# A change to a kernel

A Trainium2 kernel in raw Bass. Each change is traced through the code before it is run; then its result is given, and at the end why.

## The inputs

From the reference program:

~~~python
kernel_name = 'mk_seq_preln_d1_jaxref_r8_be3f04'
_drawn_inputs = setup_inputs
def setup_inputs(seed: int=0):
    np.random.seed(seed)
    _w = jnp.asarray
    def _L0_attn_setup():
        import jax, jax.numpy as jnp
        import numpy as np
        D_INNER, DT_RANK, D_STATE = (256, 64, 16)
        B_SZ, L = (2, 128)
        key = jax.random.key(seed)
        ks = jax.random.split(key, 4)
        x = jax.random.normal(ks[0], (B_SZ, L, D_INNER), dtype=jnp.float32)
        W_xproj = jax.random.normal(ks[1], (DT_RANK + 2 * D_STATE, D_INNER), dtype=jnp.float32) * (1.0 / np.sqrt(D_INNER))
        W_dt = jax.random.normal(ks[2], (D_INNER, DT_RANK), dtype=jnp.float32) * (1.0 / np.sqrt(DT_RANK))
        b_dt = jax.random.normal(ks[3], (D_INNER,), dtype=jnp.float32) * 0.01
        A_log = jnp.log(jnp.broadcast_to(jnp.arange(1, D_STATE + 1, dtype=jnp.float32), (D_INNER, D_STATE)))
        D = jnp.ones((D_INNER,), dtype=jnp.float32)
        return {'x': x, 'W_xproj': W_xproj, 'W_dt': W_dt, 'b_dt': b_dt, 'A_log': A_log, 'D': D}
    _L0_attn_in = _L0_attn_setup()
    def _L0_ffn_setup():
        import jax, jax.numpy as jnp
        import numpy as np
        B, S, D_IN, D_OUT, E = (4, 128, 256, 256, 32)
        MASK_DENSITY = 0.3
        THRESH = 0.5
        key = jax.random.key(seed)
        k_x, k_w, k_m, k_r = jax.random.split(key, 4)
        x = jax.random.normal(k_x, (B, S, D_IN), dtype=jnp.float32)
        bound = np.sqrt(1.0 / D_IN) * np.sqrt(3.0)
        weight = jax.random.uniform(k_w, (D_OUT, D_IN), minval=-bound, maxval=bound, dtype=jnp.float32)
        scale = jnp.ones((D_OUT,), dtype=jnp.float32)
        expert_masks = (jax.random.uniform(k_m, (E, D_OUT, D_IN)) < MASK_DENSITY).astype(jnp.float32)
        router_w = 0.01 * jax.random.normal(k_r, (E, D_IN), dtype=jnp.float32)
        return {'x': x, 'weight': weight, 'scale': scale, 'expert_masks': expert_masks, 'router_w': router_w}
    _L0_ffn_in = _L0_ffn_setup()
    _d = {'L0_attn_x': _L0_attn_in['x'], 'L0_attn_W_xproj': _L0_attn_in['W_xproj'], 'L0_attn_W_dt': _L0_attn_in['W_dt'], 'L0_attn_b_dt': _L0_attn_in['b_dt'], 'L0_attn_A_log': _L0_attn_in['A_log'], 'L0_attn_D': _L0_attn_in['D'], 'L0_ffn_weight': _L0_ffn_in['weight'], 'L0_ffn_scale': _L0_ffn_in['scale'], 'L0_ffn_expert_masks': _L0_ffn_in['expert_masks'], 'L0_ffn_router_w': _L0_ffn_in['router_w']}
    _x0 = _d['L0_attn_x']
    _d['L0_attn_x'] = jax.random.normal(jax.random.fold_in(jax.random.key(seed), 1), (2, 1024, 256), dtype=_x0.dtype)
    del _x0
    return _d
def setup_inputs(seed=0):
    import zlib
    import numpy as np
    out = dict(_drawn_inputs(seed))
    spreads = {'L0_attn_D': (1.0, 0.2), 'L0_ffn_scale': (1.0, 0.2)}
    factors = {'L0_attn_b_dt': 8.0}
    for name, (base, spread) in spreads.items():
        noise = np.random.default_rng([zlib.crc32(name.encode()), seed]).standard_normal(out[name].shape)
        drawn = base * np.exp(spread * noise) if base else spread * noise
        out[name] = jnp.asarray(drawn.astype(out[name].dtype))
    for name, factor in factors.items():
        out[name] = (out[name] * factor).astype(out[name].dtype)
    return out
~~~

## The kernel

This version passes the check below. Parts that the changes do not touch are left out, as marked.

~~~python
import concourse.bass as bass
from concourse import mybir
from contextlib import ExitStack
P = 128
B, L, D = 2, 1024, 256
R, N = 64, 16
E = 32
T = B * L
TB = T // P
LB = L // P
# ... lines 11 to 38 stand in the diff
        def sb(name, shape, dt=fp32):
            return ctx.enter_context(nc.sbuf_tensor(name, shape, dt))
        def sem(name):
            return ctx.enter_context(nc.semaphore(name))
        cst = sb("cst", [P, C_END])
        ident = cst[:, C_ID:C_ID + P]
        ident16 = sb("ident16", [P, P], fp16)
# ... lines 46 to 50 left out
        xn = sb("xn", [P, TB, D])
        xnT = sb("xnT", [P, DH, T])
        rows = sb("rows", [P, TB, ROW])
# ... lines 54 to 63 left out
        scale_bc = sb("scale_bc", [P, D])
# ... lines 65 to 73 left out
        bc3 = sb("bc3", [96, T], bf16)
        st = sb("st", [P, TB, 6])
        mv = sb("mv", [P, TB, 2])
        ve = sb("ve", [P, TB])
        lnv = sb("lnv", [P, TB])
        r0 = sb("r0", [P, TB])
        rr = sb("rr", [P, TB])
        rt = sb("rt", [P, TB])
# ... lines 82 to 89 stand in the diff
        route = cb[:, 2:4, :]
        mask_sb = sb("mask_sb", [P, 4, DH, D])
        mask_upper = mask_sb[:, :, :, :].bitcast(bf16).rearrange("p j h (i w) -> p j h i w", w=2)[:, :, :, :, 1]
        wT = sb("wT", [P, E, DH, D], fp16)
        flat = "p a l -> p (a l)"
        before = prod[:, :, :].rearrange(flat)
        wx_nat = before[0:96, 1024:1024 + D]
        wd_nat = before[:, 1536:1536 + DH * R].rearrange("p (h r) -> p h r", h=DH)
        early = wT[:, :, :, :].rearrange("p e h o -> p (e h o)").bitcast(fp32)
# ... lines 99 to 103 left out
        w_neg, w_pos = (early[:, n * HC:(n + 1) * HC].rearrange("p (h i) -> p h i", h=DH) for n in range(12, 14))
        after = dA[:, :, :].rearrange(flat)
# ... lines 106 to 133 stand in the diff
        w_ps = bank[:, 7, :]
        r_ps = bank[:, 6, :]
        delta_ps = r_ps
        rw_ps, rw_mid_ps = r_ps[:, 0:DH * E], r_ps[:, DH * E:2 * DH * E]
        mask_ps = w_ps[:, 0:DH * D // 2].bitcast(bf16)
        s_x = [sem(f"x_loaded{q}") for q in range(4)]
        s_cst = sem("constants_loaded")
        s_early = sem("early_weights_loaded")
# ... lines 142 to 149 stand in the diff
        s_wsb = sem("weights_evacuated")
        s_w2 = sem("second_layer_weights_evacuated")
# ... lines 152 to 156 left out
        s_rstd = sem("rstd_ready")
# ... lines 158 to 179 left out
        s_dve = sem("dve_step")
# ... lines 181 to 192 left out
        s_wm = sem("expert_weights_ready")
# ... lines 194 to 196 left out
        s_shift = sem("shift_ready")
# ... lines 198 to 200 left out
        s_lo = sem("low_parts_ready")
        s_lov = sem("low_parts_ready_from_vector")
# ... lines 203 to 229 stand in the diff
        lanes = slice(R, 96)
        PROMPT = 2
        LAG = 3
        POOLED = TB - 4
        Q4 = TB // 4
        x1_bank = (4, 5, 2, 3, 5, 2, 3, 0)
        logit_bank = (6, 7)
        upto_bank, rank_bank, te_bank = 6, 4, 7
        sign_ps = bank[:, 1, :]
        pool_turns = [k for k in range(TURNS) if k % N in POOL_STATES]
# ... lines 240 to 242 left out
        def b_buffer(k):
            half = of_pool[k] % 2
# ... lines 245 to 248 left out
        LOGITS_AT = {2 * N + 8 + t: t for t in range(LB)}
# ... lines 250 to 257 left out
        block = ctx.enter_context(nc.Block())
        @block.sync
        def _(sp):
# ... lines 261 to 263 left out
            sp.dma_start(rw_nat[:, :], router_w).then_inc(s_late, 16)
            sp.dma_start(dsk[:, :], d_skip.rearrange("(h p) -> p h", p=P),
                         allow_slow_non_contiguous=True).then_inc(s_late, 16)
            sp.dma_start(scale_bc[:, :], scale.partition_broadcast(P)).then_inc(s_late, 16)
            def write_bc(b):
                sp.wait_ge(s_low, LH * (b + 1))
                sp.dma_start(bc_rows[b, :, :], xd[lanes, :]).then_inc(s_dump, 16)
            def load_c(k):
                b, n = k // (DH * N), k % N
                if k >= RING:
                    sp.wait_ge(s_prod, k - RING + 1)
                if k % (DH * N) == 0:
                    sp.wait_ge(s_dump, 16 * (b + 1))
                sp.dma_start(cb[:, k % RING, :], bc_rows[b, N + n, :].partition_broadcast(P)).then_inc(s_c[k % RING], 16)
            def load_b(i):
                k = pool_turns[i]
                b, n = k // (DH * N), k % N
                if i >= 2:
                    sp.wait_ge(s_scan, pool_turns[i - 2] + 1)
# ... lines 283 to 290 stand in the diff
            if pool_turns:
                sp.wait_ge(s_xnps, 2 * DH * LH)
                load_b(0)
            load_c(2)
# ... lines 295 to 326 stand in the diff
            pool.tensor_scalar(w_pos[:, :, :], w_nat[:, :, :], 0.25, None, ALU.is_gt).then_inc(s_sign, 1)
            pool.wait_ge(s_sign, 2)
            pool.tensor_tensor(w_nat[:, :, :], w_pos[:, :, :], w_neg[:, :, :], ALU.subtract).then_inc(s_wq, 1)
            for dh in range(DH):
                pool.tensor_scalar(diag_d[:, dh, :], ident, dsk[:, dh:dh + 1], None, ALU.mult).then_inc(s_diag, 1)
            pool.wait_ge(s_rstd, 2)
            for t in range(POOLED, TB):
                pool.tensor_scalar(xn[:, t, :], x_sb[:, t, :], mv[:, t, 0:1], rstd[:, t:t + 1],
                                   ALU.subtract, ALU.mult).then_inc(s_xnpool, 1)
            def bx(k):
                i, b, dh = of_pool[k], k // (DH * N), k // N % DH
                pool.wait_ge(s_bload[i % 2], 16 * (i // 2 + 1))
                pool.wait_ge(s_u, 2 if k < N else 4 if k < 2 * N else 8)
                pool.tensor_tensor(b_buffer(k), b_buffer(k), u[:, dh, b * L:(b + 1) * L], ALU.mult).then_inc(s_gbx, 1)
# ... lines 341 to 347 left out
            def bc_subtract_high(c):
                pool.wait_ge(s_bchi, c + 1)
                pool.tensor_tensor(bc_rest[lanes, c, :], xd[lanes, c * HC:(c + 1) * HC], bc3[lanes, L + c * HC:L + (c + 1) * HC],
                                   ALU.subtract).then_inc(s_rest, 1)
                pool.wait_ge(s_rest, c + 1)
            def bc_subtract_middle(c):
                pool.wait_ge(s_bcmid, c + 1)
                pool.tensor_tensor(bc_low[lanes, c, :], bc_rest[lanes, c, :], bc_mid[lanes, c, :], ALU.subtract).then_inc(s_bclow, 1)
# ... lines 356 to 366 left out
            for q in range(Q4 // 2):
                pool.wait_ge(s_hi, q + 1)
# ... lines 369 to 376 stand in the diff
                if t % LB == 0:
                    pool.wait_ge(s_topw, t // LB + 1)
                if t >= LB and t % 4 == 0:
# ... lines 380 to 393 stand in the diff
            act.dma_start(wx_nat[:, :], w_xproj).then_inc(s_early, 16)
            act.dma_start(wd_nat[:, :, :], w_dt.rearrange("(h p) r -> p h r", p=P)).then_inc(s_early, 16)
# ... lines 396 to 399 left out
            def rstd_guess(n, blocks):
                act.wait_ge(s_ve, n)
                act.activation(lnv[:, blocks], ve[:, blocks], ACT.Ln).then_inc(s_lnv, 1)
                act.wait_ge(s_lnv, n)
                act.activation(r0[:, blocks], lnv[:, blocks], ACT.Exp, scale=-0.5).then_inc(s_r0, 1)
            def xnT_out(b, q, src):
                act.wait_ge(s_xnps, DH * LH * b + q + 1)
                dh, c = q % DH, q // DH
                act.activation(xnT[:, dh, b * L + c * HC:b * L + (c + 1) * HC], src, ACT.Copy).then_inc(s_xnsb, 1)
# ... lines 409 to 446 left out
            act.activation(a_exp[:, :, :], alog[:, :, :], ACT.Exp).then_inc(s_amul, 1)
            low_out(0, 0, bank[:, 4, :])
            rstd_guess(2, slice(LB, TB))
            low_out(0, 1, bank[:, 5, :])
            for m in range(2):
                soft_part(m, bank[:, m, :])
            for q in range(DH * LH):
                xnT_out(1, q, bank[:, xn_bank[q], :])
            def load_mask(e):
                act.dma_start(mask_sb[:, e % 4, :, :], masks[e:e + 1, :, :].rearrange("e (h p) i -> p (e h) i", p=P)
                              ).then_inc(s_mask[e % 4], 16)
            def mask_out(e):
# ... lines 459 to 466 stand in the diff
                if k in pool_turns:
                    to = b_ps[k % 2]
# ... lines 469 to 474 left out
                act.activation(to, delta[:, dh, b * L:(b + 1) * L], ACT.Exp, scale=a_neg[:, dh, n:n + 1]).then_inc(s_da, 1)
            def y_out(g, c=None):
                act.wait_ge(s_sum, N * (g + 1) if c is None else TURNS + c)
# ... lines 478 to 482 left out
            for k in range(TURNS):
# ... lines 484 to 508 left out
                if k == ROUTER_AT + 1:
                    act.wait_ge(s_wps, 2)
                    act.activation(rwT[:, :, :], rw_ps.rearrange("p (h e) -> p h e", h=DH), ACT.Copy).then_inc(s_w2, 1)
                    act.activation(rw_part[:, :, :], rw_ps.rearrange("p (h e) -> p h e", h=DH), ACT.Copy,
                                   scale=-1.0 / D).then_inc(s_w2, 1)
# ... lines 514 to 519 left out
            act.activation(ident16[:, :], ident, ACT.Copy).then_inc(s_cast, 1)
            act.activation(tri_bf[:, :], cst[:, C_TRI:C_TRI + P], ACT.Copy).then_inc(s_cast, 1)
            act.activation(ones_bf[:, :], cst[:, C_ONE:C_ONE + P], ACT.Copy).then_inc(s_cast, 1)
            def x1_out(r):
                act.wait_ge(s_yps, r + 1)
# ... lines 525 to 531 stand in the diff
            def exp_of(half):
                t = slice(half * LB, (half + 1) * LB)
                act.wait_ge(s_diffs, half + 1)
                act.activation(ex[:, t, :], diff[:, t, :], ACT.Exp).then_inc(s_ex, 1)
            act.wait_ge(s_bx, of_dve[TURNS])
            if pool_turns:
                act.wait_ge(s_gbx, len(pool_turns))
            for r in range(4):
                x1_out(r)
# ... lines 541 to 581 stand in the diff
            def then_next(ins):
                step[0] += 1
                ins.then_inc(s_dve, 1)
                dve.wait_ge(s_dve, step[0])
            def norm_stats(blocks, src=x_sb, between=None):
                for t in range(blocks.start, blocks.stop):
                    if x_wait and t % 4 == 0:
                        dve.wait_ge(s_x[t // 4], 16)
                    last = dve.bn_stats(st[:, t, :], src[:, t, :])
# ... lines 591 to 593 left out
                for t in range(blocks.start, blocks.stop):
                    last = dve.bn_aggr(mv[:, t, :], st[:, t, :])
                then_next(last)
                dve.tensor_scalar(ve[:, blocks], mv[:, blocks, 1], EPS, None, ALU.add).then_inc(s_ve, 1)
# ... lines 598 to 609 left out
            def bc_parts():
                half = [slice(c * HC, (c + 1) * HC) for c in range(LH)]
# ... lines 612 to 670 left out
            for k in range(TURNS):
                if k % N == 0 and k:
                    dve.wait_ge(s_u, 4 if k == N else 8)
# ... lines 674 to 681 left out
            def stats(half, first):
                for t in range(half * LB + first * 4, half * LB + first * 4 + 4):
                    if t % 2 == 0:
                        dve.wait_ge(s_x1, t // 2 + 1)
                    last = dve.bn_stats(st[:, t, :], x1[:, t, :])
                if first == 0:
                    return
                then_next(last)
                for t in range(half * LB, half * LB + LB):
                    last = dve.bn_aggr(mv[:, t, :], st[:, t, :])
# ... lines 692 to 698 stand in the diff
                then_next(dve.tensor_tensor(rt[:, blocks], rr[:, blocks], ve[:, blocks], ALU.mult))
# ... lines 700 to 707 stand in the diff
                logits = bank[:, logit_bank[half], 0:LB * E].rearrange("p (t e) -> p t e", e=E)
                dve.wait_ge(s_logit, half + 1)
                then_next(dve.tensor_reduce(mx[:, t], logits, AX.X, ALU.max))
                dve.tensor_tensor(diff[:, t, :], logits, mx[:, t].unsqueeze(2).to_broadcast([P, LB, E]), ALU.subtract).then_inc(s_diff, 1)
            def one_hot(half):
                t = slice(half * LB, (half + 1) * LB)
                dve.wait_ge(s_diff, half + 1)
                then_next(dve.scalar_tensor_tensor(cand[:, t, :], diff[:, t, :], 0.0, from_end, ALU.is_equal, ALU.mult))
                then_next(dve.tensor_reduce(first[:, t], cand[:, t, :], AX.X, ALU.max))
                dve.tensor_tensor(oh[:, t, :], from_end, first[:, t].unsqueeze(2).to_broadcast([P, LB, E]), ALU.is_equal).then_inc(s_oh, 1)
            def scaled(half):
                t = slice(half * LB, (half + 1) * LB)
                dve.tensor_tensor(diff[:, t, :], diff[:, t, :], rstd[:, t].unsqueeze(2).to_broadcast([P, LB, E]),
                                  ALU.mult).then_inc(s_diffs, 1)
            def weights(half):
# ... lines 723 to 771 stand in the diff
            for e in range(0, E, 8):
# ... lines 773 to 801 stand in the diff
            pe.wait_ge(s_cst, 16)
            pe.wait_ge(s_early, 16 * EARLY)
            for dh in range(DH):
                pe.transpose(wx_ps[:, 96 * dh:96 * dh + 96], wx_nat[:, dh * P:(dh + 1) * P], ident[0:96, 0:96])
            for dh in range(DH):
                mm = pe.transpose(wd_ps[:, dh * P:(dh + 1) * P], wd_nat[:, dh, :], ident)
            mm.then_inc(s_wps, 1)
            def turn_xn(b, q, dst):
                dh, c = q % DH, q // DH
                for t in range(4):
                    blk = b * LB + 4 * c + t
                    if blk < POOLED:
                        pe.wait_ge(s_xn, blk + 1)
                    else:
                        pe.wait_ge(s_xnpool, blk - POOLED + 1)
                    mm = pe.transpose(dst[:, t * P:(t + 1) * P], xn[:, blk, dh * P:(dh + 1) * P], ident)
                mm.then_inc(s_xnps, 1)
            def project(b, c, dst):
                cols = slice(b * L + c * HC, b * L + (c + 1) * HC)
                pe.wait_ge(s_xnsb, DH * LH * b + DH * (c + 1))
                for dh in range(DH):
                    mm = pe.matmul(dst[0:96, :], wxT[:, dh, :], xnT[:, dh, cols], start=(dh == 0), stop=(dh == DH - 1))
# ... lines 824 to 850 left out
            def b_rows(k):
# ... lines 852 to 854 left out
                for c in range(LH):
                    cols = slice(b * L + c * HC, b * L + (c + 1) * HC)
                    mm = pe.matmul(b_ps[k % 2][:, c * HC:(c + 1) * HC], pick[:, n:n + 1].to_broadcast([96, P]),
                                   bc3[:, cols], start=True, stop=True)
                mm.then_inc(s_bready, 1)
            def turn_signs(dst):
                for ic in range(DH):
                    for oc in range(DH):
                        mm = pe.transpose(dst[:, ic * D + oc * P:ic * D + (oc + 1) * P],
                                          w_nat[:, oc, ic * P:(ic + 1) * P], ident)
                mm.then_inc(s_wps, 1)
            def turn_mask(e, j, times):
                pe.wait_ge(s_mask[j], times)
                pe.wait_ge(s_wt, e)
                for ic in range(DH):
                    for oc in range(DH):
                        mm = pe.transpose(mask_ps[:, ic * D + oc * P:ic * D + (oc + 1) * P],
# ... lines 872 to 900 left out
            for k in range(TURNS):
# ... lines 902 to 915 left out
                if k == ROUTER_AT:
                    pe.wait_ge(s_dsb, B * DH * LH - 2)
                    pe.wait_ge(s_u, B * DH * LH)
                    for dh in range(DH):
                        mm = pe.transpose(rw_ps[:, E * dh:E * dh + E], rw_nat[:, dh * P:(dh + 1) * P], ident[0:E, 0:E])
                    mm.then_inc(s_wps, 1)
                if k == CENTRE_AT:
                    pe.wait_ge(s_w2, 2)
                    for dh in range(DH):
                        here = rw_mid_ps[:, E * dh:E * dh + E]
                        pe.matmul(here, ident, rwT[:, dh, :], start=True, stop=False)
                        pe.matmul(here, cst[:, C_ONE:C_ONE + P], rw_part[:, 0, :], start=False, stop=False)
                        mm = pe.matmul(here, cst[:, C_ONE:C_ONE + P], rw_part[:, 1, :], start=False, stop=True)
# ... lines 929 to 933 left out
                if k in LOGITS_AT:
                    pe.wait_ge(s_w2, 4)
                    for dh in range(DH):
                        mm = logits(0, LOGITS_AT[k], dh, first=(dh == 0))
# ... lines 938 to 945 left out
            def turn_x1(r):
                for t in range(2):
                    for dh in range(DH):
                        blk = 2 * r + t
                        mm = pe.transpose(bank[:, x1_bank[r], t * D + dh * P:t * D + (dh + 1) * P],
# ... lines 951 to 961 left out
            for c in range(LH):
                pe.wait_ge(s_yT, GROUPS + c)
                for t in range(4 * c, 4 * c + 4):
                    mm = logits(1, t, 1, first=False)
            mm.then_inc(s_logit, 1)
# ... lines 967 to 970 left out
            def keep_clock(n, dst):
                for _ in range(n):
                    pe.matmul(dst, ident16[:, :], wT[:, 0, :, :].rearrange("p h o -> p (h o)"), start=True, stop=True)
            pe.wait_ge(s_oh, 2)
            pe.wait_ge(s_cast, 3)
            oh_f = oh[:, :, :].rearrange("p t e -> p (t e)")
# ... lines 977 to 1027 stand in the diff
    import numpy as np
    c = np.zeros((P, C_END), np.float32)
    c[:, C_ID:C_ID + P] = np.eye(P)
# ... lines 1031 to 1037 stand in the diff
def kernel(**inputs):
    import numpy as _np
# ... lines 1040 to 1052 left out
~~~

## The check

Each version is built for the chip and then run in the instruction-level simulator with its race detector on. The run must end, and the outputs must be finite and agree with the reference within bounds. A version can fail by a data race, a semaphore race, a deadlock, NaN or inf, wrong values, a read of memory that it has not written, or a refusal by the build. The simulator fills memory that was never written with NaN and refuses most reads of bytes that still belong to an earlier tile.

## Change 1, to the kernel above

~~~diff
--- before.py
+++ after.py
@@ -11,28 +11,22 @@
 DH = D // P
 HC = 512
 LH = L // HC
-M = 64
-TILES = 64
-SLOTS = TILES * M
-BLOCKS = SLOTS // P
-QUADS = TILES // 4
-LOADS = QUADS // 2
-ROW = 2 * D + 2
+PIECES = TB + E - 1
+ROW = 2 * D + 1
 RING = 4
 POOL_STATES = (2, 5, 8, 11, 14)
 GROUPS = B * DH
 TURNS = GROUPS * N
 MASK_FROM = N + 4
-SPAN = 2 * D + 2 - D
-SKIP = 2 * T
+SPAN = D + 1
 EPS = 1e-5
-C_ID, C_TRI, C_ONE, C_RE, C_TILE, C_GO, C_TOK, C_END = 0, 128, 256, 384, 416, 480, 992, 1008
+C_ID, C_TRI, C_ONE, C_RE, C_NUM, C_BLK, C_GO, C_TOK, C_PIECE, C_END = 0, 128, 256, 384, 416, 448, 464, 976, 992, 1040
 def selective_scan_then_routed_ternary_ffn(nc, x, w_xproj, w_dt, b_dt, a_log, d_skip,
                                            weight, scale, masks, router_w, consts, out):
     fp32, fp16, bf16 = mybir.dt.float32, mybir.dt.float16, mybir.dt.bfloat16
     i32 = mybir.dt.int32
     ALU, ACT, AX = mybir.AluOpType, mybir.ActivationFunctionType, mybir.AxisListType
-    xs = nc.dram_tensor("sorted_tokens", (SLOTS, ROW), fp32, kind="Internal").ap()
+    xs = nc.dram_tensor("sorted_tokens", (T, ROW), fp32, kind="Internal").ap()
     bc_rows = nc.dram_tensor("bc_rows", (B, 2 * N, L), fp32, kind="Internal").ap()
     ctx = ExitStack()
     with ctx:
@@ -82,8 +76,8 @@
         rstd = sb("rstd", [P, TB])
         shift = sb("shift", [P, TB])
         dA = sb("dA", [P, RING, L])
-        xs_sb = sb("xs_sb", [P, 4, 4, ROW])
-        h_and_prod = xs_sb[:, :, :, :].rearrange("p s t c -> p (s t c)")
+        xs_sb = sb("xs_sb", [P, TB, ROW])
+        h_and_prod = xs_sb[:, :, :].rearrange("p t c -> p (t c)")
         h = h_and_prod[:, 0:RING * L].rearrange("p (a l) -> p a l", a=RING)
         prod = h_and_prod[:, RING * L:2 * RING * L].rearrange("p (a l) -> p a l", a=RING)
         cb = sb("cb", [P, RING, L])
@@ -106,28 +100,28 @@
         diff, ex, cand, where = (after[:, n * TB * E:(n + 1) * TB * E].rearrange("p (t e) -> p t e", t=TB)
                                  for n in range(4))
         upto = cand.rearrange("p t e -> p (t e)")
-        past = after[0:TILES, 4 * TB * E:4 * TB * E + E]
-        xsT = xn[:, :, :].rearrange("p t d -> p (t d)")[:, 0:2 * 2 * 4 * 3 * M // 2].bitcast(fp16).rearrange(
-            "p (j b q t) -> p j b q t", j=2, b=2, q=4)
-        xsT_tiles = xsT.rearrange("p j b q (s t) -> p j (b q) s t", t=M)
-        y_sb = cb[:, 0:2, :].rearrange("p j (q t d) -> p (j q) t d", t=2, d=D)
+        past = after[0:PIECES, 4 * TB * E:4 * TB * E + E]
+        at_piece = after[:, 4 * TB * E + E:4 * TB * E + E + PIECES * TB].rearrange("p (s t) -> p s t", t=TB)
+        AT = 4 * TB * E + E + PIECES * TB
+        vertex_0, vertex, of_piece = after[:, AT:AT + TB], after[:, AT + TB:AT + 2 * TB], after[:, AT + 2 * TB:AT + 2 * TB + PIECES]
+        xsT = xn[:, :, :].rearrange("p t d -> p (t d)").bitcast(fp16).rearrange("p (b q t) -> p b q t", b=TB, q=4)
         high_low = rows[:, :, 0:D].bitcast(fp16)
         x1 = rows[:, :, SPAN:SPAN + D]
-        top_w, token = rows[:, :, SPAN - 2], rows[:, :, SPAN - 1]
+        token = rows[:, :, SPAN - 1].bitcast(i32)
+        top_w = sb("top_w", [P, TB])
+        weighted = sb("weighted", [P, TB])
         mx = sb("mx", [P, TB])
         se = sb("se", [P, TB])
         spare = route[:, 1, L // 2:L]
         first = sb("first", [P, TB])
         oh = spare[:, 0:TB * E // 2].bitcast(bf16).rearrange("p (t e) -> p t e", t=TB)
-        cnt, cnt_t, ntile, incl, base = (spare[:, TB * E // 2 + n * E:TB * E // 2 + (n + 1) * E] for n in range(5))
-        cnt, cnt_t = cnt.bitcast(i32), cnt_t.bitcast(i32)
+        off_i, blk_i, turn_at, incl, base = (spare[:, TB * E // 2 + n * E:TB * E // 2 + (n + 1) * E] for n in range(5))
+        off_i, blk_i = off_i.bitcast(i32), blk_i.bitcast(i32)
         pos_f = sb("pos_f", [P, TB])
         pos = sb("pos", [P, TB], i32)
-        te_f = route[0:TILES, 0, L // 2:L // 2 + 1]
-        te = sb("te", [1, TILES], i32)
-        no_token = sb("no_token", [P, 8])
-        to_token = sb("to_token", [P, 8], i32)
-        zero = wT[:, E - 4:E, :, :].rearrange("p e h o -> p (e h o)").bitcast(fp32)[:, 0:ROW]
+        te_f = route[0:PIECES, 0, L // 2:L // 2 + 1]
+        pieces = sb("pieces", [1, 2 * PIECES], i32)
+        last_piece = sb("last_piece", [1, TB], i32)
         bank = ctx.enter_context(nc.psum_tensor("bank", [P, 8, HC], fp32))
         yacc = bank[:, 0:2, :].rearrange("p c n -> p (c n)")
         b_ps = [bank[:, 4 - 2 * n:6 - 2 * n, :].rearrange("p c n -> p (c n)") for n in range(2)]
@@ -142,8 +136,6 @@
         s_alog = sem("a_log_loaded")
         s_late = sem("late_weights_loaded")
         s_mask = [sem(f"mask_loaded{j}") for j in range(4)]
-        s_zero = sem("zeros_ready")
-        s_zeroed = sem("sorted_zeroed")
         s_cast = sem("constants_cast")
         s_wq = sem("ternary_ready")
         s_wps = sem("weights_transposed")
@@ -203,27 +195,23 @@
         s_logit = sem("logits_ready")
         s_diff = sem("diff_ready")
         s_diffs = sem("scaled_diff_ready")
-        s_tcol = sem("tile_experts_in_a_column")
-        s_trow = sem("tile_experts_in_a_row")
+        s_tcol = sem("piece_experts_in_a_column")
+        s_trow = sem("piece_experts_in_a_row")
         s_ex = sem("exp_ready")
         s_oh = sem("onehot_ready")
         s_inblk = sem("ranks_in_expert_ready")
         s_rank = sem("ranks_ready")
         s_pos = sem("positions_ready")
-        s_te = sem("tile_experts_ready")
+        s_te = sem("pieces_ready")
         s_scat = sem("scattered")
-        s_xs = [sem(f"sorted_loaded{j}") for j in range(4)]
-        s_xs0 = sem("first_quad_loaded")
-        s_tps = sem("quad_transposed")
-        s_tsb = sem("quad_evacuated")
-        s_mm = sem("quad_multiplied")
-        s_none = sem("no_token_found")
-        s_to = sem("to_token_ready")
-        s_ysb = sem("tiles_scaled")
-        s_fin = sem("block_finished")
-        s_out = [sem(f"quad_sent{f}") for f in range(4)]
-        s_pad = sem("padding_zeroed")
-        s_topw = sem("softmax_weights_ready")
+        s_xs = [sem(f"sorted_block_loaded{b}") for b in range(TB)]
+        s_tps = sem("block_transposed")
+        s_tsb = sem("block_evacuated")
+        s_mm = sem("piece_multiplied")
+        s_scaled = sem("pieces_scaled")
+        s_acc = sem("piece_added")
+        s_out = sem("blocks_sent")
+        s_topw = sem("tokens_ready")
         x_v = x.rearrange("b (t p) d -> p b t d", p=P)
         out_v = out.rearrange("b l d -> (b l) d")
         EARLY, LATE = 3, 4
@@ -283,8 +271,6 @@
                 if k >= masks_done:
                     sp.wait_ge(s_mps, E - 2 + 2 * (i % 2))
                 sp.dma_start(b_buffer(k), bc_rows[b, n, :].partition_broadcast(P)).then_inc(s_bload[i % 2], 16)
-            def write_zeros(blk):
-                sp.dma_start(xs[blk * P:(blk + 1) * P, :], zero).then_inc(s_zeroed, 16)
             write_bc(0)
             load_c(0)
             load_c(1)
@@ -295,32 +281,19 @@
             load_c(3)
             if pool_turns:
                 load_b(1)
-            sp.wait_ge(s_zero, 1)
             for k in range(TURNS):
                 for i in range(2, len(pool_turns)):
                     if k == max(pool_turns[i - 2], masks_done - 2 + 2 * (i % 2) if pool_turns[i] >= masks_done else 0):
                         load_b(i)
                 if k + RING < TURNS:
                     load_c(k + RING)
-                if k < N:
-                    write_zeros(2 * k)
-                    write_zeros(2 * k + 1)
                 if k == N - 4:
                     write_bc(1)
-            xs_v = xs.rearrange("(g t p) c -> g p t c", t=4, p=P)
             sp.wait_ge(s_scat, 16 * TB)
-            for g in range(LOADS):
-                if g >= 4:
-                    sp.wait_ge(s_tps, 2 * g - 6)
-                    sp.wait_ge(s_fin, 4 * g - 12)
-                if g == 0:
-                    sp.dma_start(xs_sb[:, 0, 0:2, :], xs_v[0, :, 0:2, :]).then_inc(s_xs0, 16)
-                    sp.dma_start(xs_sb[:, 0, 2:4, :], xs_v[0, :, 2:4, :]).then_inc(s_xs[0], 16)
-                else:
-                    sp.dma_start(xs_sb[:, g % 4, :, :], xs_v[g]).then_inc(s_xs[g % 4], 16)
+            for b in range(TB):
+                sp.dma_start(xs_sb[:, b, :], xs[b * P:(b + 1) * P, :]).then_inc(s_xs[b], 16)
         @block.gpsimd
         def _(pool):
-            pool.memset(zero, 0.0).then_inc(s_zero, 1)
             pool.wait_ge(s_late, 16 * LATE)
             pool.wait_ge(s_cst, 16)
             pool.tensor_scalar(w_neg[:, :, :], w_nat[:, :, :], -0.25, None, ALU.is_lt).then_inc(s_sign, 1)
@@ -369,8 +342,6 @@
                 pool.tensor_tensor(high_low[:, 4 * q:4 * q + 4, D:2 * D], xn[:, 4 * q:4 * q + 4, :],
                                    high_low[:, 4 * q:4 * q + 4, 0:D], ALU.subtract).then_inc(s_lo, 1)
             pool.wait_ge(s_lo, Q4 // 2)
-            pool.memset(xsT_tiles[:, :, :, 1, :].rearrange("p j a t -> p (j a) t"), 0.0).then_inc(s_pad, 1)
-            pool.wait_ge(s_zeroed, 16 * BLOCKS)
             for t in range(TB):
                 if t == 0 or t == PROMPT:
                     pool.wait_ge(s_pos, 1 if t == 0 else 2)
@@ -380,14 +351,15 @@
                     pool.wait_ge(s_lov, t // 4 - Q4 // 2 + 1)
                 pool.indirect_dma_start(xs, bass.IndirectOffsetOnAxis(ap=pos[:, t:t + 1], axis=0),
                                         rows[:, t, :], None).then_inc(s_scat, 16)
-            for q in range(QUADS):
-                f = q % 4
-                for blk in range(2):
-                    pool.wait_ge(s_fin, q * 2 + (blk + 1))
-                    pool.indirect_dma_start(out_v, bass.IndirectOffsetOnAxis(ap=to_token[:, 2 * f + blk:2 * f + blk + 1], axis=0),
-                                            y_sb[:, f, blk, :], None, bounds_check=T - 1, oob_is_err=False).then_inc(s_out[f], 16)
-            for f in range(4):
-                pool.wait_ge(s_out[f], 32 * (QUADS // 4))
+            pool.wait_ge(s_te, 1)
+            for b in range(TB):
+                last = pool.value_load(last_piece[0:1, b:b + 1], min_val=1, max_val=PIECES)
+                pool.wait_ge(s_xs[b], 16)
+                pool.wait_ge(s_acc, last)
+                here = xs_sb[:, b, :]
+                pool.indirect_dma_start(out_v, bass.IndirectOffsetOnAxis(ap=here[:, SPAN - 1:SPAN].bitcast(i32), axis=0),
+                                        here[:, SPAN:SPAN + D], None).then_inc(s_out, 16)
+            pool.wait_ge(s_out, 16 * TB)
         @block.scalar
         def _(act):
             act.dma_start(cst[:, :], consts).then_inc(s_cst, 16)
@@ -459,8 +431,6 @@
                 act.wait_ge(s_mps, e + 1)
                 if e + 4 < E:
                     load_mask(e + 4)
-                if e == E - 4:
-                    act.wait_ge(s_zeroed, 16 * BLOCKS)
                 act.activation(wT[:, e, :, :].rearrange("p h o -> p (h o)"), mask_ps, ACT.Copy).then_inc(s_wt, 1)
             def decay(k):
                 b, dh, n = k // (DH * N), k // N % DH, k % N
@@ -525,7 +495,7 @@
                 act.activation(x1[:, 2 * r:2 * r + 2, :], bank[:, x1_bank[r], :].rearrange("p (t d) -> p t d", d=D),
                                ACT.Copy).then_inc(s_x1, 1)
             def apply(t):
-                act.activation(xn[:, t, :], x1[:, t, :], ACT.Identity, scale=rstd[:, t:t + 1],
+                act.activation(xn[:, t, :], x1[:, t, :], ACT.Identity, scale=weighted[:, t:t + 1],
                                bias=shift[:, t:t + 1]).then_inc(s_xn2, 1)
             def high_part(q):
                 act.activation(high_low[:, 4 * q:4 * q + 4, 0:D], xn[:, 4 * q:4 * q + 4, :], ACT.Copy).then_inc(s_hi, 1)
@@ -541,41 +511,35 @@
             for c in range(LH):
                 y_out(GROUPS - 1, c)
             rstd_guess(3, slice(0, LB))
+            x1_out(4)
+            x1_out(5)
+            exp_of(0)
+            x1_out(6)
+            x1_out(7)
             act.wait_ge(s_shift, 1)
             act.wait_ge(s_logit, 1)
             for t in range(4):
                 apply(t)
             act.wait_ge(s_xn2, 4)
             high_part(0)
-            exp_of(0)
             for t in range(4, 8):
                 apply(t)
             act.wait_ge(s_xn2, 8)
             high_part(1)
-            for r in range(4, 8):
-                x1_out(r)
             rstd_guess(4, slice(LB, TB))
+            exp_of(1)
             act.wait_ge(s_shift, 2)
             act.wait_ge(s_logit, 2)
             for t in range(8, 12):
                 apply(t)
             act.wait_ge(s_xn2, 12)
             high_part(2)
-            exp_of(1)
             act.wait_ge(s_xn2v, 4)
             high_part(3)
-            def quad_out(q, j, head=False):
-                act.wait_ge(s_tps, q + 1)
-                if not head:
-                    act.wait_ge(s_mm, q - 1)
-                act.activation(xsT_tiles[:, j, :, 0::2, :], bank[:, j, :].bitcast(fp16).rearrange("p (a s t) -> p a s t", s=2, t=M),
+            for b in range(TB):
+                act.wait_ge(s_tps, b + 1)
+                act.activation(xsT[:, b, :, :].rearrange("p q t -> p (q t)"), bank[:, b % 2, :].bitcast(fp16)[:, 0:4 * P],
                                ACT.Copy).then_inc(s_tsb, 1)
-            act.wait_ge(s_pad, 1)
-            quad_out(0, 0, head=True)
-            quad_out(1, 1, head=True)
-            with act.Fori(1, QUADS // 2) as i:
-                for j in range(2):
-                    quad_out(i * 2 + j, j)
         @block.vector
         def _(dve):
             step = [0]
@@ -692,7 +656,7 @@
                 then_next(last)
                 blocks = slice(half * LB, half * LB + LB)
                 dve.tensor_scalar(ve[:, blocks], mv[:, blocks, 1], EPS, None, ALU.add).then_inc(s_ve, 1)
-            def rstd_and_shift(half):
+            def rstd_of(half):
                 blocks = slice(half * LB, half * LB + LB)
                 dve.wait_ge(s_r0, half + 3)
                 then_next(dve.tensor_tensor(rr[:, blocks], r0[:, blocks], r0[:, blocks], ALU.mult))
@@ -700,8 +664,6 @@
                 then_next(dve.tensor_scalar(rr[:, blocks], rt[:, blocks], -0.5, 1.5, ALU.mult, ALU.add))
                 dve.tensor_tensor(rstd[:, blocks], rr[:, blocks], r0[:, blocks], ALU.mult).then_inc(s_rstd, 1)
                 dve.wait_ge(s_rstd, half + 3)
-                dve.scalar_tensor_tensor(shift[:, blocks], mv[:, blocks, 0], -1.0, rstd[:, blocks],
-                                         ALU.mult, ALU.mult).then_inc(s_shift, 1)
             from_end = cst[:, C_RE:C_RE + E].unsqueeze(1).to_broadcast([P, LB, E])
             def largest(half):
                 t = slice(half * LB, (half + 1) * LB)
@@ -723,49 +685,64 @@
                 t = slice(half * LB, (half + 1) * LB)
                 dve.wait_ge(s_ex, half + 1)
                 then_next(dve.tensor_reduce(se[:, t], ex[:, t, :], AX.X, ALU.add))
-                dve.reciprocal(top_w[:, t], se[:, t])
-                dve.tensor_copy(token[:, t], cst[:, C_TOK + half * LB:C_TOK + (half + 1) * LB]).then_inc(s_topw, 1)
+                then_next(dve.reciprocal(top_w[:, t], se[:, t]))
+                then_next(dve.tensor_tensor(weighted[:, t], rstd[:, t], top_w[:, t], ALU.mult))
+                dve.scalar_tensor_tensor(shift[:, t], mv[:, t, 0], -1.0, weighted[:, t], ALU.mult, ALU.mult).then_inc(s_shift, 1)
+                dve.tensor_scalar(token[:, t], cst[:, C_TOK + half * LB:C_TOK + (half + 1) * LB], -1.0, None, ALU.add).then_inc(s_topw, 1)
             stats(0, 0)
             stats(0, 1)
             largest(0)
-            rstd_and_shift(0)
+            rstd_of(0)
+            scaled(0)
             one_hot(0)
+            weights(0)
             largest(1)
             one_hot(1)
-            scaled(0)
-            weights(0)
+            stats(1, 0)
             dve.wait_ge(s_rank, 1)
             then_next(dve.tensor_tensor_scan(upto[:, :], cst[:, C_GO:C_GO + E * TB], bank[:, upto_bank, :], 0.0, ALU.mult, ALU.add))
-            then_next(dve.tensor_scalar(cnt[:, :], upto[:, TB - 1::TB], float(M - 1), None, ALU.add))
             dve.tensor_tensor(where[:, :, :], bank[:, rank_bank, :].rearrange("p (t e) -> p t e", e=E),
                               upto[:, :].rearrange("p (e t) -> p t e", e=E), ALU.add).then_inc(s_inblk, 1)
-            then_next(dve.tensor_scalar(cnt_t[:, :], cnt[:, :], M.bit_length() - 1, None, ALU.arith_shift_right))
-            then_next(dve.tensor_copy(ntile[:, :], cnt_t[:, :]))
-            then_next(dve.tensor_tensor_scan(incl[:, :], cst[:, C_ONE:C_ONE + E], ntile[:, :], 0.0, ALU.mult, ALU.add))
-            then_next(dve.tensor_tensor(base[:, :], incl[:, :], ntile[:, :], ALU.subtract))
+            then_next(dve.tensor_tensor_scan(incl[:, :], cst[:, C_ONE:C_ONE + E], upto[:, TB - 1::TB], 0.0, ALU.mult, ALU.add))
+            then_next(dve.tensor_tensor(base[:, :], incl[:, :], upto[:, TB - 1::TB], ALU.subtract))
             dve.wait_ge(s_inblk, 1)
             for t in (slice(0, PROMPT), slice(PROMPT, TB)):
-                then_next(dve.scalar_tensor_tensor(where[:, t, :], base[:, :].unsqueeze(1).to_broadcast([P, t.stop - t.start, E]),
-                                                   float(M), where[:, t, :], ALU.mult, ALU.add))
+                then_next(dve.tensor_tensor(where[:, t, :], base[:, :].unsqueeze(1).to_broadcast([P, t.stop - t.start, E]),
+                                            where[:, t, :], ALU.add))
                 then_next(dve.tensor_tensor(where[:, t, :], where[:, t, :], oh[:, t, :], ALU.mult))
                 then_next(dve.tensor_reduce(pos_f[:, t], where[:, t, :], AX.X, ALU.add))
                 dve.tensor_copy(pos[:, t], pos_f[:, t]).then_inc(s_pos, 1)
-            then_next(dve.tensor_scalar(past, incl[0:TILES, :], cst[0:TILES, C_TOK:C_TOK + 1], None, ALU.is_lt))
-            dve.tensor_reduce(te_f, past, AX.X, ALU.add).then_inc(s_tcol, 1)
-            stats(1, 0)
             stats(1, 1)
-            dve.wait_ge(s_trow, 1)
-            dve.tensor_scalar(te[:, :], bank[0:1, te_bank, 0:TILES], float(E - 1), None, ALU.min).then_inc(s_te, 1)
-            rstd_and_shift(1)
+            rstd_of(1)
             scaled(1)
+            weights(1)
             for t in range(TB - 4, TB):
-                dve.tensor_scalar(xn[:, t, :], x1[:, t, :], mv[:, t, 0:1], rstd[:, t:t + 1],
+                dve.tensor_scalar(xn[:, t, :], x1[:, t, :], mv[:, t, 0:1], weighted[:, t:t + 1],
                                   ALU.subtract, ALU.mult).then_inc(s_xn2v, 1)
-            weights(1)
             for q in range(Q4 // 2, Q4):
                 dve.wait_ge(s_hi, q + 1)
                 dve.tensor_tensor(high_low[:, 4 * q:4 * q + 4, D:2 * D], xn[:, 4 * q:4 * q + 4, :],
                                   high_low[:, 4 * q:4 * q + 4, 0:D], ALU.subtract).then_inc(s_lov, 1)
+            def tables():
+                then_next(dve.tensor_copy(off_i[:, :], base[:, :]))
+                then_next(dve.tensor_scalar(blk_i[:, :], off_i[:, :], P.bit_length() - 1, None, ALU.arith_shift_right))
+                then_next(dve.scalar_tensor_tensor(turn_at[:, :], blk_i[:, :], float(TB - 1), cst[:, C_NUM:C_NUM + E], ALU.min, ALU.add))
+                then_next(dve.tensor_scalar(past, turn_at[0:PIECES, :], cst[0:PIECES, C_TOK:C_TOK + 1], None, ALU.is_le))
+                dve.tensor_reduce(te_f, past, AX.X, ALU.add).then_inc(s_tcol, 1)
+                then_next(dve.tensor_tensor(where[:, :, :], base[:, :].unsqueeze(1).to_broadcast([P, TB, E]),
+                                            cst[:, C_TOK:C_TOK + TB].unsqueeze(2).to_broadcast([P, TB, E]), ALU.is_lt))
+                then_next(dve.tensor_reduce(vertex_0, where[:, :, :], AX.X, ALU.add))
+                dve.tensor_tensor(vertex, vertex_0, cst[:, C_BLK:C_BLK + TB], ALU.add).then_inc(s_tcol, 1)
+                dve.wait_ge(s_tcol, 2)
+                then_next(dve.tensor_tensor(at_piece[:, :, :], vertex.unsqueeze(1).to_broadcast([P, PIECES, TB]),
+                                            cst[:, C_PIECE:C_PIECE + PIECES].unsqueeze(2).to_broadcast([P, PIECES, TB]), ALU.is_equal))
+                then_next(dve.tensor_reduce(of_piece, at_piece[:, :, :], AX.X, ALU.add))
+                dve.wait_ge(s_trow, 1)
+                dve.tensor_scalar(pieces[:, 0::2], bank[0:1, te_bank, 0:PIECES], -1.0, float(E - 1), ALU.add, ALU.min)
+                dve.scalar_tensor_tensor(pieces[:, 1::2], bank[0:1, te_bank, 0:PIECES], -1.0, cst[0:1, C_PIECE:C_PIECE + PIECES],
+                                         ALU.mult, ALU.add)
+                dve.tensor_scalar(last_piece[:, :], bank[0:1, te_bank, 64:64 + TB], 1.0, float(PIECES), ALU.max, ALU.min).then_inc(s_te, 1)
+            tables()
             dve.wait_ge(s_wt, E)
             dve.wait_ge(s_w2, 4)
             dve.wait_ge(s_wps, 5)
@@ -773,29 +750,34 @@
                 eight = wT[:, e:e + 8, :, :].rearrange("p e h o -> p e (h o)")
                 signs = sign_ps if e < E // 2 else wqT[:, :, :].rearrange("p h o -> p (h o)")
                 dve.tensor_tensor(eight, eight, signs.unsqueeze(1).to_broadcast([P, 8, DH * D]), ALU.mult).then_inc(s_wm, 1)
-            def finish(q, s, times, sent=None):
-                f, rows_of = s % 4, xs_sb[:, s // 2, 2 * (s % 2):2 * (s % 2) + 2, :]
-                here = slice(2 * f, 2 * f + 2)
-                dve.wait_ge(s_xs0 if s == 0 and sent is None else s_xs[s // 2], times)
-                if sent is not None:
-                    dve.wait_ge(s_out[f], sent)
-                dve.tensor_scalar(no_token[:, here], rows_of[:, :, SPAN - 1], 0.0, float(SKIP), ALU.is_equal, ALU.mult).then_inc(s_none, 1)
-                dve.wait_ge(s_mm, q + 1)
-                dve.tensor_tensor(y_sb[:, f, :, :], bank[:, 2 + f, :].rearrange("p (t d) -> p t d", t=2),
-                                  scale_bc[:, :].unsqueeze(1).to_broadcast([P, 2, D]), ALU.mult).then_inc(s_ysb, 1)
-                dve.wait_ge(s_none, q + 1)
-                dve.scalar_tensor_tensor(to_token[:, here], no_token[:, here], -1.0, rows_of[:, :, SPAN - 1],
-                                         ALU.add, ALU.add).then_inc(s_to, 1)
-                dve.wait_ge(s_ysb, q + 1)
-                dve.wait_ge(s_to, q + 1)
-                for blk in range(2):
-                    dve.scalar_tensor_tensor(y_sb[:, f, blk, :], y_sb[:, f, blk, :], rows_of[:, blk, SPAN - 2:SPAN - 1],
-                                             rows_of[:, blk, SPAN:SPAN + D], ALU.mult, ALU.add).then_inc(s_fin, 1)
-            for s in range(8):
-                finish(s, s, 16, sent=32 if s >= 4 else None)
-            with dve.Fori(1, QUADS // 8) as i:
-                for s in range(8):
-                    finish(i * 8 + s, s, i * 16 + 16, sent=i * 64 + 32 * (s // 4))
+            def scale_pair(p):
+                n = min(2, PIECES - 2 * p)
+                here = bank[:, 2 + p % 6, 0:n * D].rearrange("p (n d) -> p n d", d=D)
+                dve.wait_ge(s_mm, 2 * p + n)
+                dve.tensor_tensor(here, here, scale_bc[:, :].unsqueeze(1).to_broadcast([P, n, D]), ALU.mult).then_inc(s_scaled, 1)
+            def add_piece(i, b):
+                if i < TB:
+                    dve.wait_ge(s_xs[i], 16)
+                dve.wait_ge(s_scaled, i // 2 + 1)
+                if i:
+                    dve.wait_ge(s_acc, i)
+                acc = xs_sb[:, bass.ds(b, 1), SPAN:SPAN + D].rearrange("p b d -> p (b d)")
+                dve.scalar_tensor_tensor(acc, bank[:, 2 + i // 2 % 6, (i % 2) * D:(i % 2 + 1) * D], of_piece[:, i:i + 1], acc,
+                                         ALU.mult, ALU.add).then_inc(s_acc, 1)
+            def blocks_of(i):
+                n = min(4, PIECES - i)
+                _, blocks = nc.values_load_multi_w_load_instructions(
+                    pieces[0:1, 2 * i + 1:2 * (i + n):2], engines=[mybir.EngineType.DVE], min_val=0, max_val=TB - 1,
+                    skip_runtime_bounds_check_because="a piece's block is its number less a count of at least so many")
+                return blocks
+            dve.wait_ge(s_te, 1)
+            scale_pair(0)
+            for i in range(PIECES):
+                if i % 4 == 0:
+                    blocks = blocks_of(i)
+                add_piece(i, blocks[i % 4])
+                if i % 2 == 0 and i + 2 < PIECES:
+                    scale_pair(i // 2 + 1)
         @block.tensor
         def _(pe):
             wd_ps, wx_ps = bank[0:R, 6, 0:D], bank[:, 6, D:D + DH * 96]
@@ -977,51 +959,47 @@
             pe.matmul(bank[:, upto_bank, :].rearrange("p (e t) -> p e t", e=E), ones_bf[:, :], oh[:, :, :].rearrange("p t e -> p e t"),
                       start=True, stop=True)
             pe.matmul(bank[:, rank_bank, :], tri_bf[:, :], oh_f, start=True, stop=True).then_inc(s_rank, 1)
-            pe.wait_ge(s_tcol, 1)
-            pe.matmul(bank[0:1, te_bank, 0:TILES], te_f, ident[0:TILES, 0:TILES], start=True, stop=True).then_inc(s_trow, 1)
+            pe.wait_ge(s_tcol, 2)
+            pe.matmul(bank[0:1, te_bank, 0:PIECES], te_f, ident[0:PIECES, 0:PIECES], start=True, stop=True)
+            pe.matmul(bank[0:1, te_bank, 64:64 + TB], ident[:, P - 1:P], vertex, start=True, stop=True).then_inc(s_trow, 1)
+            pe.wait_ge(s_wm, E // 8 - 1)
+            keep_clock(14, bank[:, 5, :])
             pe.wait_ge(s_te, 1)
             pe.wait_ge(s_wm, E // 8)
-            def turn(q, s, times, head=False):
-                j = s % 2
-                pe.wait_ge(s_xs0 if s == 0 and head else s_xs[s // 2], times)
-                if not head:
-                    pe.wait_ge(s_tsb, q - 1)
-                tps = bank[:, j, :].bitcast(fp16)
-                parts = xs_sb[:, s // 2, 2 * (s % 2):2 * (s % 2) + 2, 0:D].bitcast(fp16)
-                for blk in range(2):
-                    for part in range(4):
-                        at = (4 * blk + part) * P
-                        mm = pe.transpose(tps[:, at:at + P], parts[:, blk, part * P:(part + 1) * P], ident16[:, :])
+            def turn(b):
+                pe.wait_ge(s_xs[b], 16)
+                if b >= 2:
+                    pe.wait_ge(s_tsb, b - 1)
+                tps = bank[:, b % 2, :].bitcast(fp16)
+                parts = xs_sb[:, b, 0:D].bitcast(fp16)
+                for part in range(4):
+                    mm = pe.transpose(tps[:, part * P:(part + 1) * P], parts[:, part * P:(part + 1) * P], ident16[:, :])
                 mm.then_inc(s_tps, 1)
-            def experts_of(q):
-                _, experts = nc.values_load_multi_w_load_instructions(
-                    te[0:1, bass.ds(q * 4, 4)], engines=[mybir.EngineType.PE], min_val=0, max_val=E - 1,
+            def of_pieces(i, which, top):
+                n = min(4, PIECES - i)
+                _, values = nc.values_load_multi_w_load_instructions(
+                    pieces[0:1, 2 * i + which:2 * (i + n):2], engines=[mybir.EngineType.PE], min_val=0, max_val=top,
                     skip_runtime_bounds_check_because="VectorE takes the minimum with E - 1, and a count is not negative")
-                return experts
-            def multiply(q, f, experts, head=False):
-                pe.wait_ge(s_tsb, q + 1)
-                if not head:
-                    pe.wait_ge(s_ysb, q - 3)
-                for tile in range(4):
-                    blk, odd = tile // 2, tile % 2
-                    for part in range(4):
-                        mm = pe.matmul(bank[:, 2 + f, blk * D:(blk + 1) * D],
-                                       xsT[:, f % 2, blk, part, odd * M:odd * M + P],
-                                       wT[:, bass.ds(experts[tile], 1), part % 2, :].rearrange("p e o -> p (e o)"),
-                                       start=(odd == 0 and part == 0), stop=(odd == 1 and part == 3))
+                return values
+            def multiply(i, e, b):
+                p = i // 2
+                if i < TB:
+                    pe.wait_ge(s_tsb, i + 1)
+                if p >= 6 and i % 2 == 0:
+                    pe.wait_ge(s_acc, 2 * (p - 6) + 2)
+                for part in range(4):
+                    mm = pe.matmul(bank[:, 2 + p % 6, (i % 2) * D:(i % 2 + 1) * D],
+                                   xsT[:, bass.ds(b, 1), part, :].rearrange("p b t -> p (b t)"),
+                                   wT[:, bass.ds(e, 1), part % 2, :].rearrange("p e o -> p (e o)"),
+                                   start=(part == 0), stop=(part == 3))
                 mm.then_inc(s_mm, 1)
-            experts = [experts_of(q) for q in range(2)]
-            keep_clock(14, bank[:, 5, :])
-            for s in range(8):
-                turn(s, s, 16, head=(s < 2))
-                if s:
-                    multiply(s - 1, (s - 1) % 4, experts[(s - 1) % 2], head=(s < 5))
-                    experts[(s - 1) % 2] = experts_of(s + 1)
-            with pe.Fori(1, QUADS // 8) as i:
-                for s in range(8):
-                    turn(i * 8 + s, s, i * 16 + 16)
-                    multiply(i * 8 + (s - 1), (s - 1) % 4, experts_of(i * 8 + (s - 1)))
-            multiply(QUADS - 1, 3, experts_of(QUADS - 1))
+            turn(0)
+            for i in range(PIECES):
+                if i % 4 == 0:
+                    experts, blocks = of_pieces(i, 0, E - 1), of_pieces(i, 1, TB - 1)
+                if i + 1 < TB:
+                    turn(i + 1)
+                multiply(i, experts[i % 4], blocks[i % 4])
 _INS = ['L0_attn_x', 'L0_attn_W_xproj', 'L0_attn_W_dt', 'L0_attn_b_dt', 'L0_attn_A_log', 'L0_attn_D',
         'L0_ffn_weight', 'L0_ffn_scale', 'L0_ffn_expert_masks', 'L0_ffn_router_w']
 def _constants():
@@ -1031,7 +1009,9 @@
     c[:, C_TRI:C_TRI + P] = np.triu(np.ones((P, P)), 1) - 1
     c[:, C_ONE:C_ONE + P] = 1.0
     c[:, C_RE:C_RE + E] = E - np.arange(E)
-    c[:, C_TILE:C_TILE + TILES] = np.arange(TILES)
+    c[:, C_NUM:C_NUM + E] = 1 + np.arange(E)
+    c[:, C_BLK:C_BLK + TB] = np.arange(TB)
+    c[:, C_PIECE:C_PIECE + PIECES] = 1 + np.arange(PIECES)
     c[:, C_GO:C_GO + E * TB] = np.arange(E * TB) % TB > 0
     c[:, C_TOK:C_TOK + TB] = 1 + np.arange(P)[:, None] + P * np.arange(TB)
     return c
~~~

### Trace

1. Hunks in order.
- Constants: 64 tiles become `PIECES = TB + E - 1` = 47; `ROW` 513, `SPAN` 257; `xs` shrinks to T rows; new constant columns up to `C_END` = 1040.
- Buffers: `xs_sb` becomes `[P, 16, 513]`; `at_piece`, `vertex`, `of_piece` sit in `dA`; `xsT` covers all of `xn`; `top_w`, `weighted`, `pieces`, `last_piece` are new.
- Semaphores: zeroing, padding and quad ones go; `s_xs[16]`, `s_scaled`, `s_acc`, `s_out` arrive.
- sync: zero writes go; 16 block loads.
- gpsimd: memsets go; scatter kept; 16 output scatters gated by `last_piece`.
- scalar: `apply` uses `weighted`; `x1_out(4..7)` and `exp_of` move earlier; 16 `xsT` copies.
- vector: `rstd_of`, `scaled`, `weights` reordered; `tables`, `scale_pair`, `add_piece` new.
- tensor: two matmuls into bank 7, block turns in banks 0 and 1, pieces in banks 2 to 7.

2. Do the new views fit? `xs_sb` has 16*513 = 8208 floats, and `h` with `prod` need 8192. `dA` has 4096 floats; the new views end at 2048+32+752+32+47 = 2911. `xsT` needs 16*4*128 = 8192 fp16, equal to the 4096 floats of `xn`. `spare` needs 256+160 = 416 of 512. Net growth is a few hundred bytes per partition, and the total cannot be formed.

3. Is the piece arithmetic right? `base` is a token prefix count, so a slot in block t owned by expert e has `vertex` = (e+1)+t, the one-based piece e+t+1. `turn_at` = min(base//128, 15)+1+e, compared with 1+s, gives count-1 = expert, and the block is s+1-count = s-e. For s = 0: expert 0, block 0. For s = 46: expert 31, block 15. In general block s-e is at most the next expert's first block, hence at most 15, and at most s. The matmul with `ident[:, P - 1:P]` picks partition 127's `vertex`, the last piece of each block. The values close.

4. Does folding the routing weight keep the value? `weighted = rstd * top_w` and `shift = -mean * weighted`, so xn carries the weight linearly through the product; `scale_bc` is applied afterwards and the residual x1 is added unweighted by `add_piece`. The token column is written as int32 of `C_TOK - 1`, read back under the same bitcast. This closes.

5. PSUM reuse. Piece i writes bank 2 + (i//2)%6. For i = 0, 1 that is bank 2; for i = 12, 13 bank 2 again after `pe.wait_ge(s_acc, 2 * (p - 6) + 2)` = 2. `scale_pair(p)` waits for both pieces (`s_mm` 2p+2), so no DVE access meets PE in that bank. The odd piece's `start` clears bits of a half whose accumulation is already complete, which the Trainium skill's PSUM page allows, as data is kept. The last pair, p = 23, holds one piece and waits for 47. Banks 0 and 1: `turn(b)` waits `s_tsb` b-1, and `sign_ps` is done with at `s_wm` 4. Bank 7 is read by the table lines before `s_te`. `keep_clock` at `s_wm` 3 uses bank 5 and `wT[:, 0]`, finished by group 0.

6. Waits across engines. All block loads follow `s_scat` 256. `xsT` overwrites `xn` only after scatter, load and transpose, which follow the low-part subtractions. Output b waits `s_acc` at `last_piece[b]`, and `s_acc` reaches 47. `add_piece(i)` waits `s_xs[i]` for i < 16, and its block is at most i. ACT's `exp_of(0)` needs `s_diffs` 1, which DVE reaches from logits and `s_r0` 3, both earlier in ACT's order. The PE lines that feed `x1_out(4..7)` are partly left out; the printed lines show no cycle.

7. The DVE reorder. The old order was `one_hot(0)`, `largest(1)`, `one_hot(1)`, `scaled(0)`. The new order is
`rstd_of(0)`
`scaled(0)`
`one_hot(0)`.
`scaled(0)` writes in place: `dve.tensor_tensor(diff[:, t, :], diff[:, t, :], rstd..., ALU.mult).then_inc(s_diffs, 1)`. Is its own read of `diff` ordered after `largest(0)`? `rstd_of(0)` runs several instructions afterwards and ends with `dve.wait_ge(s_rstd, half + 3)`; on an in-order engine that covers the earlier write. This closes.

8. Is the write ordered before the next reader? `one_hot(0)` begins with `dve.wait_ge(s_diff, half + 1)`, that is `s_diff` >= 1. That count was given by `largest(0)`, before `scaled(0)` issued. The next instruction is `dve.scalar_tensor_tensor(cand[:, t, :], diff[:, t, :], 0.0, from_end, ALU.is_equal, ALU.mult)`, which reads `diff[:, 0:8, :]`, exactly the bytes that `scaled(0)` has just written. The only signal of that write is `s_diffs`, and DVE never waits on it; only ACT does, in `exp_of`. No `then_next` and no DVE instruction lies between.

9. Does queue order excuse it? The Trainium skill's VectorE page says that the pipeline drain does not make a same-engine read after write safe without a semaphore, and describes a reader seeing the tail of the previous write stale. So nothing printed orders the two accesses.

10. Would the values be harmed? Zero times rstd is still zero, and a nonzero difference stays nonzero, so the one-hot comes out alike whether the old or the new `diff` is read. That excuses the value, not the unordered access, which a race detector judges by ordering. Half 1 is different: `one_hot(1)` comes first and `scaled(1)` follows much later, after completed waits, so no such pair exists there.

11. The remaining new DVE lines. In `weights`, `top_w` and `weighted` go through `then_next` before each read. In `tables`, `base` is ready, each stage waits, and `s_tcol` 2 covers `te_f` and `vertex`. The two unsignalled `pieces` writes precede the `last_piece` write, whose `s_te` follows on the in-order engine. `add_piece` waits `s_scaled` and `s_acc`. `add_piece` and the table reads each take one PSUM tensor operand, which is legal. `stats(1, 0)` gives its `bn_stats` no `then_next` of their own; the `then_next` on the `upto` scan that follows covers them, and `stats(1, 1)` closes its own with `then_next`.

12. Weighing. The piece arithmetic, bank rotation and block waits hold. The one fault found is the read of `diff` by `one_hot(0)` directly behind the in-place write of `scaled(0)`; it is adjacent on every schedule and is met before the sorting stage. The forecast is a data race on `diff`, with values likely unharmed otherwise.

Verdict before the run: it fails with a data race (chance of passing: 7 in 100).

### Result

The version failed with a data race.

~~~text
RaceCondition: Single-core race (core 0)
READ(dA) without proper synchronization with prior op WRITE(dA) which is DVE instruction #222, but this READ is only synchronized with DVE instructions through #221.
Prior Instruction I-1868 : DVE TensorTensor wait:S[rstd_ready]>=3 out=[dt.float32@dA_set:[[4096, 128], [1, 256]]] in=[dt.float32@dA_set:[[4096, 128], [1, 256]], dt.float32@rstd_set:[[16, 128], [1, 8], [0, 32]]] op=AluOpType.mult  update:S[scaled_diff_ready]++1
Current Instruction I-1870 : DVE TensorScalarPtr wait:S[diff_ready]>=1 out=[dt.float32@dA_set+1024:[[4096, 128], [1, 256]]] in=[dt.float32@dA_set:[[4096, 128], [1, 256]], 0, dt.float32@cst_set+384:[[1040, 128], [0, 8], [1, 32]]] op0=AluOpType.is_equal reverse0=False op1=AluOpType.mult reverse1=False apply_transpose=False is_tensor_scalar_addr=False is_scalar_tensor_tensor=True is_tensor_tensor_scan=False negate_second_output=False  update:S[dve_step]++1
~~~

## Trying a fix

Step 8 found it: I-1868, DVE instruction #222, is the write of `scaled(0)`; I-1870, the `cand` line of `one_hot(0)`, waits only for `diff_ready` >= 1 and is covered through #221. A wait on `s_diffs` before `one_hot(0)` supplies the missing completion and keeps the new order.

~~~diff
--- before.py
+++ after.py
@@ -695,4 +695,5 @@
             rstd_of(0)
             scaled(0)
+            dve.wait_ge(s_diffs, 1)
             one_hot(0)
             weights(0)
~~~

`scaled(0)` raises `s_diffs` to 1 on completion, so `one_hot(0)` then reads settled bytes, and the one-hot is unchanged because rstd is positive. The wait needs nothing from another engine, and `scaled(1)` gives the second count only after it, so neither a deadlock nor a semaphore race follows. The remaining risk is a later fault in the register waits, dynamic slices or left-out lines that this race hid; steps 3, 5 and 6 hold. Chance of passing: 84 in 100.

The patched version passed the check.

The check confirms that the wait cures the race; the patched version was not run on a chip. The new order of calls stays. Calling `one_hot(0)` before `scaled(0)` would be another place to mend. The forecast's "steps 3, 5 and 6 hold" is too broad: in step 6, `s_logit` is raised by TensorE, not in ScalarE's order.

## Why change 1 failed

The deciding rule is in the Trainium skill's VectorE page: the drain does not make a same-engine read after write safe, and the reader can see a stale tail. A wait on the count of an earlier write of the same bytes does not supply that order.

In the passing kernel `scaled(0)` came after `one_hot(0)` and `one_hot(1)`, so no one-hot read followed the write.

On a chip (not run) the order hazard is real, but `is_equal` against 0.0 likely gives one answer for an old or a scaled element, since `rstd` is positive. The result would likely be unharmed.

The trace in hindsight. The forecast before the run was right. Step 8 decided it, by setting the wait on `s_diff` against a write that signals only `s_diffs`; step 9 gave the rule and step 10 the limit on the harm.

One detail of step 6 is false: "both earlier in ACT's order". `s_logit` is raised by TensorE, in `mm.then_inc(s_logit, 1)`; the raise of `s_r0` is earlier on ScalarE's queue, that of `s_logit` is not on that queue at all. That step's absence of a cycle also rested partly on left-out lines.

A detail of step 3 is too broad as well: `vertex` on partition 127 is the last piece of block 15 only where the last expert has a token. An empty expert at the end has `base` 2048, which the `is_lt` against at most 2048 never counts, so its piece still writes block 15, adding zero, after `last_piece[15]`, and nothing printed orders that write against the output scatter's read. The pass shows only the inputs that were run.

Recounted and right: 2911 of 4096 floats, 416 of 512, 47 pieces, `s_scat` 256 and the bank rotation. Step 11 trusted in-order completion for the two `pieces` writes. The patched version keeps those lines and passed the check, which settles that doubt, and step 6's about a cycle, for the simulator only.

To carry over. When calls are reordered on one engine and one of them updates a buffer in place, check that each later reader waits on a count given by that update, or by something ordered after its completion, and not only on that of the buffer's first write.
